# A change to a kernel

A Trainium2 kernel in raw Bass. Each change is traced through the code before it is run; then its result is given, and at the end why.

## The kernel

This version passes the check below. Parts that the changes do not touch are left out, as marked.

~~~python
from contextlib import ExitStack
import concourse.bass as bass
from concourse import mybir
F32 = mybir.dt.float32
BF16 = mybir.dt.bfloat16
F16 = mybir.dt.float16
I32 = mybir.dt.int32
ALU = mybir.AluOpType
ACT = mybir.ActivationFunctionType
AX = mybir.AxisListType
P = 128
HEADS = 8
DK = 16
RELS = 4
TYPES = 3
STEPS = 16
SLOTS = 4
BIG = 1.0e30
WIN = 8
CHUNK = 16
STRIDE = 8
PAIRS = 56
# ... lines 23 to 27 left out
SUMW = P + HEADS
ROWW = P + 2 * HEADS + 1
class Chain:
    def __init__(self, eng, sem):
        self.eng, self.sem, self.base, self.n = eng, sem, 0, 0
    def then(self, ins):
        ins.then_inc(self.sem, 1)
        self.n += 1
        self.eng.wait_ge(self.sem, self.base + self.n)
# ... lines 37 to 44 left out
    def leave(self, rounds):
        assert self.n == self.per, (self.n, self.per)
        self.base, self.n = self.start + rounds * self.per, 0
def gnn_kernel(nc, x, src, dst, edge_type, node_type, Wk, bk, Wq, bq, Wv, bv, Wa, ba, rel_pri, rel_att,
               rel_msg, skip, ln_g, ln_b, eps, W1, b1, g1, be1, W2, b2, g2, be2, out):
    N = x.shape[0]
    E = src.shape[0]
    NB = -(-N // P)
    LASTN = N - (NB - 1) * P
    NT = -(-E // P)
    TAIL = NT * P - E
    SG = -(-(NT + NB - 1) // P)
    S = SG * P
    ROUNDS = S // STEPS
    ENTRIES = 2 * S
    LG = ENTRIES // P
    MERGES = 13
    MR = 2 * -(-(LG + NB - 1) // (2 * MERGES))
    PADNODE = NB * P - 1
    EC = 7
    assert NB % EC == 0 and NB % 2 == 1 and PADNODE >= N and TAIL > 0 and ROUNDS % SLOTS == 0 and SG > 2
    assert 2 * STEPS * SLOTS == P
    NPAD = NB * P
    NCONST = 49
    NW = NPAD // WIN
    WC = NB * WIN
    AG = -(-(NT + NW - 1) // P)
    AROUNDS = 4 * -(-(NT + NW - 1) // (4 * STRIDE))
    ASTEPS = AROUNDS * STRIDE
    ARING = 4 * STRIDE
    NCHUNK = -(-NT // CHUNK)
    NV = PAIRS * -(-(NW + NCHUNK - 1) // PAIRS)
    AGROUPS = NV // PAIRS
    HALFI = AG * P // 2
    assert AG * P - P < ASTEPS <= AG * P and HALFI <= 2048 and NW + NCHUNK - 1 <= NV and AGROUPS % 2 == 0
    assert PAIRS * WIN <= 512 and NV % (2 * STRIDE) == 0 and CHUNK * P <= 2048 and STRIDE == 8 and NV <= 1024
    FULLE = [d for d in range(64, 4000) if E % d == 0][0]
    dram = nc.dram_tensor
    dst_p = dram("dst_p", (NT, P), I32).ap()
    src_p = dram("src_p", (NT, P), I32).ap()
    typ_p = dram("typ_p", (NT, P), I32).ap()
    sorted_d = dram("sorted_d", (NT * P, 3), I32).ap()
    kvtab = dram("kvtab", (NPAD * RELS, 2 * P), F32).ap()
    rec_d = dram("rec_d", (ROUNDS + 1, P, REC), F32).ap()
    reset_d = dram("reset_d", (S, P), F32).ap()
# ... lines 90 to 99 stand in the diff
            return ctx.enter_context(nc.sbuf_tensor(name, shape, dt))[:, :]
        sems = {}
        def sem(name):
            if name not in sems:
                sems[name] = ctx.enter_context(nc.semaphore(name))
            return sems[name]
        psum = ctx.enter_context(nc.psum_tensor("psum", [P, 8 * 512], F32))[:, :]
        bank = [psum[:, i * 512:(i + 1) * 512] for i in range(8)]
        A2 = LG * ROWW
        A3 = A2 + NB * (SUMW + 1)
        AR = max(10 * S, SLOTS * STEPS * 2 * P, A3 + ENTRIES, A3 + EC * (SUMW + P))
        QW = max(NB * 3 * P, 2 * NPAD + 6 * EC * P, 4 * ENTRIES)
        arena = sb("arena", [P, AR])
        X = sb("X", [P, NB * P])
        acc_s = sb("acc", [P, max(NB * SUMW, NPAD + TYPES * P)])
        Qsplit = sb("Qsplit", [P, QW], BF16)
        blks = sb("blks", [1, SLOTS * STEPS], I32)
        work = sb("work", [P, PAIRS * WC // 2 + 186])
        taken = [0]
        def part(n):
            taken[0] += n
            assert taken[0] <= work.shape[1]
            return work[:, taken[0] - n:taken[0]]
# ... lines 123 to 162 left out
        keyslot = sb("keyslot", [P, 2 * ARING])
        ungate = sb("ungate", [P, NB])
        def W(i):
            return arena[:, i * S:(i + 1) * S]
# ... lines 167 to 171 left out
        assert NB <= P and SG * (NB - 1) <= S
# ... lines 173 to 179 left out
        one_lo, one_hi, one_loT = W(7)[:, 0:P], acc_s[:, 0:NB], acc_s[:, P:2 * P]
        row_i, row_f = acc_s[:, 2 * P:3 * P].bitcast(I32), acc_s[:, 3 * P:4 * P]
# ... lines 182 to 186 left out
        types_i = acc_s[0:TYPES, 0:NPAD].bitcast(I32)
        onehot3 = acc_s[0:TYPES, 0:NPAD]
        acc = acc_s[:, 0:NB * SUMW]
# ... lines 190 to 197 left out
        Wq_s = acc_s[:, NPAD:NPAD + TYPES * P]
        types_s = hotT.bitcast(F32)[0:TYPES, 0:EC * P]
        RECS = 4
# ... lines 201 to 207 left out
        kv_slot = [arena[:, u * STEPS * 2 * P:(u + 1) * STEPS * 2 * P] for u in range(SLOTS)]
        xg_slot = [arena[:, u * STEPS * P:(u + 1) * STEPS * P] for u in range(SLOTS)]
# ... lines 210 to 220 left out
        assert A2 <= STEPS * 2 * P
        assert 2 * MERGES * P <= 2 * STEPS * P and MERGES <= 15
        plist = arena[:, 0:A2]
        pl = plist.rearrange("p (g c) -> p g c", c=ROWW)
        acc2 = arena[:, A2:A3]
# ... lines 226 to 229 left out
        seg2 = arena[0:HEADS, A3:A3 + ENTRIES]
# ... lines 231 to 236 left out
        assert 4 * MS + LG <= 512
# ... lines 238 to 242 left out
        mcount = arena[0:1, A3:A3 + MS * (LG - 1)]
        assert A3 + max(ENTRIES, MS * (LG - 1)) <= AR and ENTRIES + 1 <= 2 * STEPS * P and 2 * ENTRIES <= Qf.shape[1]
# ... lines 245 to 254 left out
        assert OUTS * EW <= 2 * STEPS * P and 16 * EC <= min(stat.shape[1], P)
        fin = arena[:, A3:A3 + EC * SUMW]
        kept, aggr = (arena[:, A3 + EC * SUMW + j * EW:A3 + EC * SUMW + (j + 1) * EW] for j in range(2))
        types_n = arena[0:TYPES, A3 + EC * SUMW + 2 * EW:A3 + EC * SUMW + 3 * EW]
        keep = ntype_f
        NR = NB // EC
        HALF = 3
        assert A3 + EC * SUMW + 3 * EW <= AR
        itw = acc_s[:, 0:HALFI].bitcast(F16)
# ... lines 264 to 273 stand in the diff
        EDGES = AG * P
        dst_rows = work[:, spare:spare + EDGES].bitcast(I32)
        src_rows = arena[:, AR - EDGES:AR].bitcast(I32)
        win_key, low_key = arena[:, 0:EDGES], arena[:, EDGES:2 * EDGES]
        A0 = 2 * EDGES
        pair_hot = [arena[:, A0 + u * WC // 2:A0 + (u + 1) * WC // 2].bitcast(F16) for u in range(ARING)]
        low_hot = [hot[:, u * P // 2:(u + 1) * P // 2].bitcast(F16) for u in range(ARING)]
        key_tmp = [arena[:, A0 + j * 512:A0 + (j + 1) * 512] for j in range(6)]
        key_out = [[arena[:, A0 + (6 + 2 * u + j) * 512:A0 + (7 + 2 * u + j) * 512] for j in range(2)] for u in range(2)]
# ... lines 283 to 302 stand in the diff
        y1 = Qf[:, 0:NPAD]
        y2 = arena[:, SLOTS * STEPS * P:SLOTS * STEPS * P + NPAD]
        CH = [(c, min(c + 512, NPAD)) for c in range(0, NPAD, 512)]
        assert NPAD + 3 * EW <= Qf.shape[1] and SLOTS * STEPS * P + NPAD <= AR
# ... lines 307 to 309 left out
            return a.rearrange("p (b c) -> p b c", c=w)
        def spread(a, n):
            return a.unsqueeze(2).to_broadcast([a.shape[0], a.shape[1], n])
        def load_regs(engine, row, top):
# ... lines 314 to 323 stand in the diff
                             a.rearrange("(a b) -> a b", a=FULLE)).then_inc(sem("edges_copied"), 16)
            sp.wait_ge(sem("tails_set"), 3)
            for p, t in ((dst_p, tail_d), (src_p, tail_z), (typ_p, tail_z)):
                flat = p.rearrange("t e -> (t e)")
                sp.dma_start(flat[E:NT * P].unsqueeze(0), t[:, 0:TAIL]).then_inc(sem("edges_copied"), 16)
# ... lines 329 to 333 left out
            sp.dma_start(order_b[P - 1:P, 0:NT - 1], flat[1 + (P - 1) * NT:NT * P].unsqueeze(0)).then_inc(sem("order_loaded"), 16)
            sp.wait_ge(sem("order_checked"), 1)
            unsorted = sp.value_load(unsorted_i[:, :])
            with sp.If(unsorted > 0):
                with sp.Fori(0, NT) as t:
                    sp.wait_ge(sem("tile_counted"), t + 1)
                    sp.dma_start(edge3[:, 0:1], dst_p[bass.ds(t, 1), :].rearrange("o e -> e o")).then_inc(sem("count_loaded"), 16)
                with sp.Fori(0, NT) as t:
# ... lines 342 to 345 left out
                    sp.dma_start(row_i, dst_p[bass.ds(t, 1), :].to_broadcast([P, P])).then_inc(sem("place_loaded"), 16)
# ... lines 347 to 353 left out
            sp.dma_start(tile_last[:, 0:whole],
                         dst_p[0:whole * P, P - 1:P].rearrange("(g p) o -> p (g o)", p=P)).then_inc(sem("plan_moved"), 16)
            sp.dma_start(tile_last[0:NT - 1 - whole * P, whole:whole + 1],
                         dst_p[whole * P:NT - 1, P - 1:P]).then_inc(sem("plan_moved"), 16)
            sp.dma_start(chunk_last[0:NCHUNK - 1, :],
                         dst_p[CHUNK - 1:(NCHUNK - 1) * CHUNK:CHUNK, P - 1:P]).then_inc(sem("plan_moved"), 16)
# ... lines 360 to 371 left out
            with sp.Fori(0, NK // 2) as i:
# ... lines 373 to 388 left out
            def load_round(k, u):
                load_blks(k, u, "blk_loaded")
                sp.dma_start(rec_slot[u], rec_d[bass.ds(k, 1)].rearrange("o e c -> (o e) c")).then_inc(sem(f"rec_loaded{u}"), 16)
                sp.dma_start(reset_slot[u][:, 0:P], reset_d[bass.ds(k * STEPS, STEPS), :].unsqueeze(1)
                             .to_broadcast([STEPS, HEADS, P])).then_inc(sem(f"reset_loaded{u}"), 16)
# ... lines 394 to 404 left out
                        load_round(u, u)
            for g in range(max(SG - 2, 0), SG):
                free_records(g)
            sp.wait_ge(sem("pad_set"), 1)
# ... lines 409 to 416 stand in the diff
                sp.dma_start(list_d[bass.ds(k * 2 * STEPS, 2 * STEPS), :],
                             listed[0:2 * STEPS, u * ROWW:(u + 1) * ROWW]).then_inc(sem("list_stored"), 16)
                sp.wait_ge(sem("list_stored"), 16 * (k + 1))
            store_list(0, 0)
            with sp.Fori(0, ROUNDS // SLOTS - 1) as i:
# ... lines 422 to 432 left out
            for u in range(2, SLOTS + 1):
                store_list(ROUNDS - SLOTS + u, u % SLOTS)
            sp.dma_start(pl[:, LG - 1:LG], listed_rows[:, LG - 1:LG]).then_inc(sem("list_loaded"), 16)
# ... lines 436 to 461 stand in the diff
                sp.wait_ge(sem(f"adj_stored{u}"), 16 * (NV // (2 * STRIDE)) + 1)
            def load_adjacency(g, u):
                sp.dma_start(adj_s[u], adj_d[:, bass.ds(g * (PAIRS * WC), PAIRS * WC)]).then_inc(sem(f"adj_loaded{u}"), 16)
# ... lines 465 to 467 left out
            with sp.Fori(0, AGROUPS // 2 - 1) as i:
# ... lines 469 to 475 left out
                sp.wait_ge(sem("out_made"), c + 1)
                store_out(c * EC, EC if c < NB // EC - 1 else EC - 1, c)
            sp.dma_start(out[NK * P:N, :], X[0:LASTN, NK * P:NB * P]).then_inc(sem("out_stored"), 16)
# ... lines 479 to 484 stand in the diff
            pool.iota(misc_i[:, SG:SG + 1], [[0, 1]], base=0, channel_multiplier=1).then_inc(made, 1)
            pool.wait_ge(sem("order_checked"), 1)
            unsorted = pool.value_load(unsorted_i[:, :])
            with pool.If(unsorted > 0):
                pool.sem_inc(sem("tile_free"), 1)
                with pool.Fori(0, NT) as t:
# ... lines 491 to 496 left out
            def gather(to, table, idx):
                return pool.indirect_dma_start(to, None, table, bass.IndirectOffsetOnAxis(ap=idx, axis=0))
# ... lines 499 to 514 left out
            with pool.Fori(1, ROUNDS // SLOTS) as i:
# ... lines 516 to 524 left out
            for g in range(AG):
                for to, table in ((dst_rows, dst_p), (src_rows, src_p)):
                    gather(to[:, g * P:(g + 1) * P], table, edge_tile[:, g:g + 1]).then_inc(sem("pairs_gathered"), 16)
# ... lines 528 to 530 left out
            with pool.Fori(0, NR) as i:
                link.enter(i, 8)
                pool.wait_ge(sem("fin_used"), i + 1)
                then(g_.tensor_tensor(f3, blocks(acc, i, SUMW), spread(keep[:, bass.ds(i * EC, EC)], SUMW), ALU.mult))
                g_.tensor_tensor(f3, f3, blocks(acc2, i, AW)[:, :, 0:SUMW], ALU.add).then_inc(sem("fin_made"), 1)
                pool.wait_ge(sem("kept_used"), i + 1)
                then(g_.tensor_tensor(k3, blocks(X, i), spread(ungate[:, bass.ds(i * EC, EC)], P), ALU.mult))
                pool.sem_inc(sem("kept_made"), 1)
                pool.wait_ge(sem("gelu_done"), i + 1)
                for lo, n in ((0, HALF), (HALF, EC - HALF)):
                    for t in range(TYPES):
                        then(g_.tensor_tensor(by_block(hm[:, t * EW:(t + 1) * EW])[:, lo:lo + n], h3[:, lo:lo + n],
# ... lines 543 to 548 stand in the diff
                return act.activation(to, of, ACT.Copy, **kw)
            cst = sem("consts_loaded")
            for s_, w in ((Wk_s, Wk), (Wq_s, Wq), (Wv_s, Wv), (Wa_s, Wa)):
                act.dma_start(s_.rearrange("i (t o) -> i t o", t=TYPES), w.rearrange("t i o -> i t o")).then_inc(cst, 16)
# ... lines 553 to 556 left out
            for j, b in enumerate((b1, g1, be1, b2, g2, be2)):
                act.dma_start(cols[:, j:j + 1], b.unsqueeze(1)).then_inc(cst, 16)
# ... lines 559 to 571 left out
            act.dma_start(ntype_i[0:LASTN, NK:NB], node_type[NK * P:N].unsqueeze(1)).then_inc(cst, 16)
            act.wait_ge(sem("consts_loaded"), 16 * NCONST)
            act.activation(skip_s, skip_s, ACT.Sigmoid).then_inc(sem("skip_gated"), 1)
            def copy_xmT(b, u):
                act.wait_ge(sem("xm_turned"), b + 1)
                copy(xmT[u], bank[u][:, 0:384]).then_inc(sem("xmT_copied"), 1)
            def copy_kvT(b, u):
                act.wait_ge(sem("qkv_made"), b + 1)
                copy(kvT[u], bank[2 + u][:, 0:256]).then_inc(sem("kvT_copied"), 1)
            def copy_tabk(b, u):
                act.wait_ge(sem("tab_made"), b + 1)
                act.wait_ge(sem("tab_free"), b + 1)
                copy(tab_s[u].rearrange("p (r c) -> p r c", r=RELS)[:, :, 0:P],
# ... lines 585 to 588 left out
            with act.Fori(0, NK // 2 - 1) as i:
# ... lines 590 to 600 left out
            for g in range(SG):
                act.wait_ge(sem("reca_turned"), g + 1)
                act.wait_ge(sem("recs_free"), g + 1)
                copy(rec_s[g % RECS].rearrange("e (k c s) -> e c k s", c=7, s=STEPS)[:, C_KEY:C_HEAD + 1],
                     bank[g % 2 * 2].rearrange("e (c k s) -> e c k s", c=4, s=STEPS)).then_inc(sem("reca_copied"), 1)
            def copy_hotT(k, half):
                act.wait_ge(sem("hot_turned"), 2 * k + half + 1)
                copy(hotT[:, half * 1024:(half + 1) * 1024], bank[3].bitcast(BF16)).then_inc(sem("hotT_copied"), 1)
            def copy_list(k, u):
                act.wait_ge(sem("ends_summed"), k + 1)
                copy(listed[0:2 * STEPS, u * ROWW:(u + 1) * ROWW],
# ... lines 612 to 615 left out
            with act.Fori(0, ROUNDS // SLOTS) as i:
# ... lines 617 to 624 left out
            for w, to in ((0, mT), (1, keyT)):
                for c in range(-(-LG // 4)):
                    n = min(LG - 4 * c, 4) * P
                    act.wait_ge(sem("list_turned"), w * (-(-LG // 4)) + c + 1)
                    copy(to[:, c * 512:c * 512 + n], bank[c][0:HEADS, 0:n]).then_inc(sem("list_taken"), 1)
# ... lines 630 to 635 left out
            def copy_hmT(i, js):
                for j in js:
                    act.wait_ge(sem("hm_turned"), EC * i + j + 1)
                    copy(hmT[:, j * 384:(j + 1) * 384], bank[6 + j % 2][:, 0:384]).then_inc(sem("hmT_copied"), 1)
# ... lines 640 to 644 left out
            if NR > 1:
                with act.Fori(0, NR - 1) as i:
# ... lines 647 to 653 left out
            for c, (lo, hi) in enumerate(CH):
                act.wait_ge(sem("x1_turned"), c + 1)
                copy(aggT[:, lo:hi], bank[c % 8][:, 0:hi - lo], scale=cols[:, 7:8]).then_inc(sem("agg_begun"), 1)
            for b in range(-(-AG // 4)):
                n = min(AG - 4 * b, 4) * P
# ... lines 659 to 672 stand in the diff
                for c, (lo, hi) in enumerate(CH):
                    act.wait_ge(sem("lin_made"), m * len(CH) + c + 1)
                    act.activation(y[:, lo:hi], bank[c % 8][:, 0:hi - lo], ACT.Identity,
                                   bias=cols[:, 3 * m:3 * m + 1]).then_inc(sem("lin_copied"), 1)
# ... lines 677 to 679 left out
                for lo, hi in CH:
                    act.activation(y[:, lo:hi], y[:, lo:hi], ACT.Relu, bias=stat[:, 3:4],
                                   scale=stat[:, 2:3]).then_inc(sem("relu_done"), 1)
# ... lines 683 to 687 left out
            for c in range(NR):
# ... lines 689 to 692 left out
                for b in range(EC):
                    last = act.activation(X[:, (c * EC + b) * P:(c * EC + b + 1) * P], out_r[c % OUTS][:, b * P:(b + 1) * P],
                                          ACT.Identity, bias=st[:, 2 * b:2 * b + 1], scale=st[:, 2 * b + 1:2 * b + 2])
                last.then_inc(sem("out_made"), 1)
        @block.tensor
        def _(pe):
            mm, turn = nc.tensor.matmul, nc.tensor.transpose
            PE_ = mybir.EngineType.PE
            pe.wait_ge(sem("descents_counted"), 1)
            mm(bank[0][0:1, 0:1], before_f[:, 0:1], ones_f[:, 0:1], start=True, stop=True).then_inc(sem("descents_summed"), 1)
            pe.wait_ge(sem("order_checked"), 1)
            unsorted = pe.value_load(unsorted_i[:, :])
            with pe.If(unsorted > 0):
                with pe.Fori(0, NT) as t:
                    pe.wait_ge(sem("digits_hot"), t + 1)
                    mm(bank[0][:, 0:NB], one_lo, one_hi, start=True, stop=True).then_inc(sem("count_made"), 1)
                pe.wait_ge(sem("counts_made"), 1)
                mm(bank[0][:, 0:NB], earlier, counts, start=True, stop=True)
                mm(bank[0][:, 128:128 + NB], ones_f, counts, start=True, stop=True).then_inc(sem("prefix_made"), 1)
                with pe.Fori(0, NT) as t:
# ... lines 713 to 715 left out
                    mm(bank[0][:, 0:NB], one_loT, nextp, start=True, stop=True)
                    mm(bank[0][:, 128:128 + NB], one_lo, one_hi, start=True, stop=True).then_inc(sem("base_made"), 1)
            pe.wait_ge(sem("last_made"), 1)
            for c in range(-(-NT // 512)):
                n = min(NT - c * 512, 512)
                mm(bank[c][0:NB, 0:n], ones1[:, 0:NB], last_row[:, c * 512:c * 512 + n],
                   start=True, stop=True).then_inc(sem("last_spread"), 1)
            pe.wait_ge(sem("starts_made"), 1)
            mm(bank[4][:, 0:NB], ones_f[0:NB, :], diag, start=True, stop=True).then_inc(sem("starts_spread"), 1)
# ... lines 725 to 729 left out
            def make_qkv(b, u):
# ... lines 731 to 733 left out
                for j, w in enumerate((Wk_s, Wv_s)):
                    o = bank[2 + u][:, j * P:(j + 1) * P]
                    for t in range(TYPES):
                        mm(o, w[:, t * P:(t + 1) * P], xmT[u][:, t * P:(t + 1) * P], start=(t == 0), stop=False)
                    mm(o, bias3[:, j * P:(j + 1) * P], hot3, start=False, stop=True)
                o = bank[2 + u][:, 2 * P:3 * P]
                for t in range(TYPES):
                    mm(o, xmT[u][:, t * P:(t + 1) * P], Wq_s[:, t * P:(t + 1) * P], start=(t == 0), stop=False)
                mm(o, hot3, bias3[:, 2 * P:3 * P], start=False, stop=True).then_inc(sem("qkv_made"), 1)
            def make_tab(b, u):
                pe.wait_ge(sem("tabv_copied"), b + 1)
                pe.wait_ge(sem("kvT_copied"), b + 1)
                mm(bank[4 + u], kvT[u][:, 0:P], relk, start=True, stop=True)
                mm(bank[6 + u], kvT[u][:, P:2 * P], relv, start=True, stop=True).then_inc(sem("tab_made"), 1)
# ... lines 748 to 752 left out
            with pe.Fori(0, NK // 2 - 1) as i:
# ... lines 754 to 826 left out
            regs = load_regs(PE_, blk_slot[0][:, 0:12], NB - 1)
# ... lines 828 to 842 left out
            with pe.Fori(0, ROUNDS // SLOTS) as i:
                for u in range(SLOTS):
# ... lines 845 to 847 left out
                    regs = [None] * 12 + list(load_regs(PE_, blk_slot[u][:, 12:16], NB - 1))
                    pe.wait_ge(sem("q_used"), 4 * k + 1)
                    spread_q(k, 3, regs)
# ... lines 851 to 862 left out
                    regs = load_regs(PE_, blk_slot[(u + 1) % SLOTS][:, 0:12], NB - 1)
                    for q, used in ((0, 4), (1, 2), (2, 3)):
                        pe.wait_ge(sem("q_used"), 4 * k + used)
                        spread_q(k + 1, q, regs)
# ... lines 867 to 872 left out
            for w, of in ((0, mval), (1, key8)):
                for c in range(nc4):
                    if w:
                        pe.wait_ge(sem("list_taken"), c + 1)
                    for g in range(4 * c, min(4 * c + 4, LG)):
                        last = turn(bank[c][0:HEADS, g % 4 * P:(g % 4 + 1) * P], of[:, g * HEADS:(g + 1) * HEADS], ident)
# ... lines 879 to 889 left out
            mm(bank[4][:, 0:MS], ones1, mblk_f, start=True, stop=True).then_inc(sem("att_turned"), 1)
            with pe.Fori(0, MR // 2) as i:
                for par in range(2):
                    r = 2 * i + par
                    regs = load_regs(PE_, mtile_i[:, bass.ds(r * MERGES, MERGES)], LG - 1)
                    pe.wait_ge(sem("macc_done"), MERGES * r + 1)
                    for j in range(MERGES):
                        pe.wait_ge(sem("mhot_made"), MERGES * r + j + 1)
                        mm(bank[2 + j // 3][:, j % 3 * AW:(j % 3 + 1) * AW],
                           hot[:, (par * MERGES + j) * P:(par * MERGES + j + 1) * P],
                           plist[:, bass.ds(regs[j] * ROWW, AW)], start=True, stop=True).then_inc(sem("msum_made"), 1)
            with pe.Fori(0, NR) as i:
                pe.wait_ge(sem("types_made"), i + 1)
                pe.wait_ge(sem("trans_used"), i + 1)
                for j in range(EC + 1):
# ... lines 905 to 913 left out
                    if j > 0:
                        pe.wait_ge(sem("hmT_copied"), EC * i + j)
                        o = bank[(j - 1) // 4][:, (j - 1) % 4 * P:((j - 1) % 4 + 1) * P]
                        for t in range(TYPES):
                            mm(o, hmT[:, ((j - 1) * TYPES + t) * P:((j - 1) * TYPES + t + 1) * P],
                               Wa_s[:, t * P:(t + 1) * P], start=(t == 0), stop=False)
                        last = mm(o, types_s[:, (j - 1) * P:j * P], bias3[:, 3 * P:4 * P], start=False, stop=True)
                last.then_inc(sem("trans_made"), 1)
                pe.wait_ge(sem("gains_used"), i + 1)
                for j in range(EC):
                    last = mm(bank[2 + j // 2][:, j % 2 * 256:j % 2 * 256 + 256], types_n[:, j * P:(j + 1) * P],
# ... lines 925 to 934 left out
            for b in range(-(-AG // 4)):
                pe.wait_ge(sem("keys_hot"), b + 1)
                if b >= 2:
                    pe.wait_ge(sem("keys_copied"), 2 * (b - 1))
                for j in range(2):
# ... lines 940 to 961 stand in the diff
                    pe.wait_ge(sem(f"adj_loaded{u}"), 16 * (i + 1))
                    pe.wait_ge(sem("agg_done"), (g + 1) * PAIRS)
                    a3 = adj_s[u].rearrange("p (w c) -> p w c", c=WC)
                    o = bank[u][:, 0:PAIRS * WIN].rearrange("p (w d) -> p w d", d=WIN)
                    for hi in range(NB):
                        if hi % EC == 0:
                            pe.wait_ge(sem("x1_split"), hi // EC + 1)
                        for part_ in range(3):
                            last = mm(o, x1s[:, (hi * 3 + part_) * P:(hi * 3 + part_ + 1) * P], a3[:, :, hi * WIN:(hi + 1) * WIN],
                                      start=(hi == 0 and part_ == 0), stop=(hi == NB - 1 and part_ == 2))
                    last.then_inc(sem("group_made"), 1)
            pe.wait_ge(sem("agg_done"), NV + 2 * PAIRS)
            for m, of in ((0, aggT), (1, y1)):
                for c, (lo, hi) in enumerate(CH):
# ... lines 976 to 979 left out
                    mm(bank[c % 8][:, 0:hi - lo], W12[:, m * P:(m + 1) * P], of[:, lo:hi],
# ... lines 981 to 990 left out
        def _(dve):
# ... lines 992 to 994 left out
            DVE_ = mybir.EngineType.DVE
# ... lines 996 to 1024 left out
            unsorted = dve.value_load(unsorted_i[:, :])
            srt_link = Chain(dve, sem("sort_chain"))
            then_s = srt_link.then
            def digit_hots():
                then_s(v.tensor_scalar(digits_i[:, 0:1], edge3[:, 0:1], P - 1, None, ALU.bitwise_and))
                then_s(v.tensor_scalar(digits_i[:, 1:2], edge3[:, 0:1], 7, None, ALU.arith_shift_right))
# ... lines 1031 to 1033 left out
            with dve.If(unsorted > 0):
# ... lines 1035 to 1038 left out
                with dve.Fori(0, NT) as t:
# ... lines 1040 to 1086 left out
            v.tensor_scalar(diag, ident[0:NB, 0:NB], small[0:NB, 0:1], None, ALU.mult).then_inc(sem("starts_made"), 1)
# ... lines 1088 to 1155 left out
            def heads_and_ends(g):
# ... lines 1157 to 1160 left out
                v.tensor_tensor(w[3], w[5], w[9], ALU.mult)
                v.tensor_scalar(w[1], w[5], W(5)[:, bass.ds(g * P, 1)], None, ALU.is_equal)
                then(v.tensor_scalar(w[2], w[5], W(5)[:, bass.ds(g * P + P - 1, 1)], None, ALU.is_equal))
                then(v.scalar_tensor_tensor(w[2], w[1], 0.0, w[2], ALU.is_equal, ALU.mult))
                v.tensor_tensor(w[2], w[2], w[0], ALU.mult)
                then(v.tensor_tensor(w[1], w[1], w[0], ALU.mult))
            def table_loop(first, count, arrays):
                with dve.Fori(0, count) as i:
# ... lines 1169 to 1202 left out
            v.tensor_scalar(blkT, bank[4][0:SG, 0:P], float(NB - 1), None, ALU.min).then_inc(sem("blk_made"), 1)
            for g in range(SG):
                dve.wait_ge(sem("recb_turned"), g + 1)
                dve.wait_ge(sem("recs_free"), g + 1)
                to = rec_s[g % RECS].rearrange("e (k c s) -> e c k s", c=7, s=STEPS)
                of = bank[g % 2 * 2 + 1][:, 0:3 * P].rearrange("e (c k s) -> e c k s", c=3, s=STEPS)
                v.tensor_copy(to[:, C_HEADKEY], of[:, 0])
                v.tensor_copy(to[:, C_KVROW].bitcast(I32), of[:, 1])
                v.tensor_copy(to[:, C_SRC].bitcast(I32), of[:, 2]).then_inc(sem("recb_copied"), 1)
            dve.wait_ge(sem("plan_moved"), 48)
            for g in range(AG):
                v.tensor_scalar(itw[:, g * P:(g + 1) * P], iota_f, float(g * P - HALFI), None, ALU.add)
            v.tensor_scalar(tile_last, tile_last, 3, None, ALU.arith_shift_right)
            then(v.tensor_scalar(chunk_last, chunk_last, 3, None, ALU.arith_shift_right))
# ... lines 1217 to 1220 left out
            v.tensor_scalar(first_f, first_f, float(1 - HALFI), None, ALU.add)
            then(v.tensor_scalar(reach_f, reach_f, float(1 - HALFI), None, ALU.add))
# ... lines 1223 to 1234 left out
            for g in range(AG):
                last = v.tensor_scalar(wide[:, g:g + 1], tile_f[:, g:g + 1], -1.0, float(g * P), ALU.mult, ALU.add)
# ... lines 1237 to 1239 left out
            then(v.tensor_scalar(chunk_i.bitcast(I32), edge_tile, 4, None, ALU.arith_shift_right))
            then(v.tensor_copy(virtual, chunk_i.bitcast(I32)))
            v.tensor_scalar(window8, wide, float(WIN), None, ALU.mult)
            then(v.tensor_tensor(virtual, virtual, wide, ALU.add))
            then(v.tensor_scalar(wide, virtual, float(-HALFI), None, ALU.add))
            for g in range(AG):
                if g >= 2:
                    dve.wait_ge(sem("counts_used"), SG + g)
                v.tensor_scalar(cmp[g % 2][:, 0:NV], itw[:, 0:NV], wide[:, g:g + 1], None, ALU.is_ge).then_inc(sem("counts_hot"), 1)
            dve.wait_ge(sem("counts_used"), SG + AG)
            v.tensor_scalar(cmp[1][0:NCHUNK - 1, 0:NV], itw[0:NCHUNK - 1, 0:NV], first_f[0:NCHUNK - 1], None,
                            ALU.is_ge).then_inc(sem("counts_hot"), 1)
# ... lines 1252 to 1277 stand in the diff
                v.tensor_tensor(hot[:, (par * STEPS + 4 * q) * P:(par * STEPS + 4 * q + 4) * P]
                                .rearrange("e (t n) -> e t n", n=P),
                                iota_f.unsqueeze(1).to_broadcast([P, 4, P]), spread(key, P),
                                ALU.is_equal).then_inc(made, 1)
# ... lines 1282 to 1292 left out
            def add_sums(k, ts, regs):
                for t in ts:
# ... lines 1295 to 1297 left out
                    a = acc[:, bass.ds(regs[t] * SUMW, SUMW)]
# ... lines 1299 to 1301 left out
            with dve.Fori(0, ROUNDS // SLOTS) as i:
                for u in range(SLOTS):
                    k = SLOTS * i + u
                    regs = load_regs(DVE_, blk_slot[u - 1], NB - 1)
# ... lines 1306 to 1308 left out
                    def product(q):
                        dve.wait_ge(sem("q_spread"), 4 * k + q + 1)
                        v.tensor_tensor(pr[q % 2].rearrange("e (t c) -> e t c", c=P), kv3[:, 4 * q:4 * q + 4, 0:P],
                                        bank[Q_BANK[q]].rearrange("e (t c) -> e t c", c=P),
                                        ALU.mult).then_inc(sem("q_used"), 1)
# ... lines 1314 to 1323 left out
                    add_sums(k, (0,), regs)
                    head_sums(2)
                    add_sums(k, (1,), regs)
                    dve.wait_ge(sem("att_made"), 4 * k + 2)
                    product(3)
                    add_sums(k, (2,), regs)
                    head_sums(3)
                    add_sums(k, (3, 4), regs)
# ... lines 1332 to 1335 left out
                    add_sums(k, (5, 6), regs)
# ... lines 1337 to 1339 left out
                    add_sums(k, (7, 8), regs)
# ... lines 1341 to 1346 left out
                    add_sums(k, (9,), regs)
                    for q in range(4):
                        dve.wait_ge(sem("sum_made"), STEPS * k + 4 * q + 4)
                        one_hot_quad((u + 1) % 2, (u + 1) % SLOTS, q, sem("hot_made"))
                        add_sums(k, ((10,), (11,), (12,), ())[q], regs)
# ... lines 1352 to 1355 left out
                    add_sums(k, (13,), regs)
                    dve.wait_ge(sem("exp_done"), k + 1)
                    w3 = weight.rearrange("e (t h) -> e t h", h=HEADS)
                    v.tensor_tensor(rows3[:, :, M_MAX:M_MAX + HEADS],
                                    bank[2][:, 2 * P:3 * P].rearrange("e (t h) -> e t h", h=HEADS),
                                    spread(rec_col(u, C_HEAD), HEADS), ALU.mult)
                    v.tensor_copy(rows3[:, :, M_EXP:M_EXP + HEADS], w3)
                    dve.wait_ge(sem(f"blk_loaded{u}"), 16 * (i + 1))
                    for q in range(4):
                        tt = slice(4 * q, 4 * q + 4)
                        v.tensor_tensor(rows3[:, tt, 0:P].rearrange("e t (h d) -> e t h d", d=DK),
                                        kv3[:, tt, P:2 * P].rearrange("e t (h d) -> e t h d", d=DK),
                                        w3[:, tt].unsqueeze(3).to_broadcast([P, 4, HEADS, DK]),
                                        ALU.mult).then_inc(sem("msg_ready"), 1)
# ... lines 1370 to 1538 left out
            dve.wait_ge(sem("keys_copied"), 2 * -(-AG // 4))
            dve.sem_inc(sem("pair_summed"), ARING)
            dve.sem_inc(sem("pairs_hot"), 1)
            with dve.Fori(0, AROUNDS // 4) as i:
# ... lines 1543 to 1546 left out
                for u in range(4):
                    k = 4 * i + u
                    dve.wait_ge(sem("pair_summed"), STRIDE * k + STRIDE)
# ... lines 1550 to 1566 left out
            with dve.Fori(0, AGROUPS // 2) as i:
                for u in range(2):
                    g = 2 * i + u
                    dve.wait_ge(sem("group_made"), g + 1)
                    for q in range(PAIRS // STRIDE):
                        regs = load_regs(DVE_, column_i[:, bass.ds(g * PAIRS + q * STRIDE, STRIDE)], NPAD - WIN)
# ... lines 1573 to 1612 left out
            def output_scales(c):
# ... lines 1614 to 1617 left out
                v.scalar_tensor_tensor(mean, mean, -1.0, root, ALU.mult, ALU.mult).then_inc(sem("scales_made"), 1)
# ... lines 1619 to 1642 left out
~~~

## The check

Each version is built for the chip and then run in the instruction-level simulator with its race detector on. The run must end, and the outputs must be finite and agree with the reference within bounds. A version can fail by a data race, a semaphore race, a deadlock, NaN or inf, wrong values, a read of memory that it has not written, or a refusal by the build. The simulator fills memory that was never written with NaN and refuses most reads of bytes that still belong to an earlier tile. The race detector takes semaphore waits and drains, with what follows from them, as order. Queue order serves between TensorE's matmuls and transposes, except in the row-tile case below; on another engine it does not order a compute instruction's write after an earlier compute instruction's read, whatever the distance. It also counts as data races, when nothing orders them, two engines on one PSUM bank and 32-partition quadrant, reads included; two matmuls from different row tiles of one tiling mode into one bank and quadrant; and two Pool instructions in which different Q7 cores both read or both write the same 16 partitions, the cores being counted from each operand's start partition. A wait on an engine's compute instruction covers its earlier compute instructions. Most reads of SBUF or PSUM bytes last written under another tensor's name are refused, padding included.

## Change 1, to the kernel above

~~~diff
--- before.py
+++ after.py
@@ -90,10 +90,9 @@
     blk_d = dram("blk_d", (ROUNDS + 1, STEPS), I32).ap()
     list_d = dram("list_d", (2 * STEPS + ENTRIES, ROWW), F32).ap()
     adj_d = dram("adj_d", (P, NV * WC), F16).ap()
-    region_d = dram("region_d", (AG, P), I32).ap()
-    clear_d = dram("clear_d", (1, AG * P + 1), I32).ap()
+    banks_d = dram("banks_d", (AG, P // STRIDE), I32).ap()
     room_d = dram("room_d", (AG, P // STRIDE), I32).ap()
-    finished_d = dram("finished_d", (1, NV), I32).ap()
+    finished_d = dram("finished_d", (1, NV // 2), I32).ap()
     column_d = dram("column_d", (1, NV), I32).ap()
     with ExitStack() as ctx:
         def sb(name, shape, dt=F32):
@@ -264,10 +263,11 @@
         cmp = [acc_s[:, (u + 1) * HALFI:(u + 2) * HALFI].bitcast(BF16) for u in range(2)]
         plan = acc_s[:, 3 * HALFI:5 * HALFI]
         turned = acc_s[0:AG, 3 * HALFI:3 * HALFI + P].bitcast(I32)
-        turned2 = acc_s[0:AG, 3 * HALFI + P:3 * HALFI + 2 * P].bitcast(I32)
+        turned_f = acc_s[0:AG, 3 * HALFI + P:3 * HALFI + 2 * P]
         room_t = acc_s[0:AG, 3 * HALFI + 2 * P:3 * HALFI + 2 * P + P // STRIDE].bitcast(I32)
-        clear0 = acc_s[0:1, 3 * HALFI + 3 * P - 1:3 * HALFI + 3 * P].bitcast(I32)
-        finished_r = acc_s[0:1, 3 * HALFI + 3 * P:3 * HALFI + 3 * P + NV].bitcast(I32)
+        banks_f, banks_t = (acc_s[0:AG, 3 * HALFI + 2 * P + j * P // STRIDE:3 * HALFI + 2 * P + (j + 1) * P // STRIDE] for j in (1, 2))
+        banks_t = banks_t.bitcast(I32)
+        finished_r = acc_s[0:1, 3 * HALFI + 3 * P:3 * HALFI + 3 * P + NV // 2].bitcast(I32)
         column_r = acc_s[0:1, 3 * HALFI + 3 * P + NV:3 * HALFI + 3 * P + 2 * NV].bitcast(I32)
         chunk_f = acc_s[0:1, 2 * HALFI:2 * HALFI + NV]
         assert 3 * P + 2 * NV <= 2 * HALFI and (NW - 1) * WIN >= N and 5 * HALFI <= acc_s.shape[1] and NCHUNK - 1 <= P
@@ -283,20 +283,16 @@
         A1 = A0 + max(ARING * WC // 2, 10 * 512)
         iota_w = arena[:, A1:A1 + WC // 2].bitcast(F16)
         iota_l = arena[:, A1 + WC // 2:A1 + WC // 2 + P // 2].bitcast(F16)
-        WK = ARING * P // 2 + STRIDE * WC
         A2_ = A1 + WC // 2 + P // 2
-        region_i = arena[0:1, A2_:A2_ + ASTEPS].bitcast(I32)
-        room_i = arena[0:1, A2_ + ASTEPS:A2_ + ASTEPS + AROUNDS].bitcast(I32)
-        clear_i = work[0:1, WK:WK + ASTEPS].bitcast(I32)
-        column_i = arena[0:1, A2_ + ASTEPS + AROUNDS:A2_ + ASTEPS + AROUNDS + NV].bitcast(I32)
-        finished_i = arena[0:1, A2_ + ASTEPS + AROUNDS + NV:A2_ + ASTEPS + AROUNDS + 2 * NV].bitcast(I32)
-        assert WK + ASTEPS <= work.shape[1]
+        banks_i, room_i = (arena[0:1, A2_ + j * AROUNDS:A2_ + (j + 1) * AROUNDS].bitcast(I32) for j in range(2))
+        column_i = arena[0:1, A2_ + 2 * AROUNDS:A2_ + 2 * AROUNDS + NV].bitcast(I32)
+        finished_i = arena[0:1, A2_ + 2 * AROUNDS + NV:A2_ + 2 * AROUNDS + NV + NV // 2].bitcast(I32)
         adj_stage = [work[:, ARING * P // 2 + u * STRIDE * WC // 2:ARING * P // 2 + (u + 1) * STRIDE * WC // 2].bitcast(F16)
                      for u in range(2)]
         adj_s = [a[:, 0:PAIRS * WC // 2].bitcast(F16) for a in (work, arena)]
         x1s = Qsplit[:, 0:NB * 3 * P]
         left = [arena[:, u * EC * P:(u + 1) * EC * P] for u in range(2)]
-        assert A2_ + ASTEPS + AROUNDS + 2 * NV <= AR and 2 * EC * P <= 2 * EDGES
+        assert A2_ + 2 * AROUNDS + 2 * NV <= AR and 2 * EC * P <= 2 * EDGES
         assert ARING * P // 2 + STRIDE * WC <= 2 * STEPS * P + STEPS * ROWW and spare + EDGES <= work.shape[1]
         assert A2_ >= PAIRS * WC // 2
         aggT = acc_s[:, 0:NPAD]
@@ -314,10 +310,13 @@
             return nc.values_load_multi_w_load_instructions(
                 row, engines=(engine,), min_val=0, max_val=top,
                 skip_runtime_bounds_check_because="the schedule is clamped")[1]
+        def load_counts(engine, row, low, top):
+            return nc.values_load_multi_w_load_instructions(row, engines=(engine,), min_val=low, max_val=top)[1]
         ctx.enter_context(nc.allow_non_contiguous_dma(reason="a few columns of the inputs, once"))
         block = ctx.enter_context(nc.Block())
         @block.sync
         def _(sp):
+            SP_ = mybir.EngineType.SP
             for name, a, p in (("dst", dst, dst_p), ("src", src, src_p), ("typ", edge_type, typ_p)):
                 flat = p.rearrange("t e -> (t e)")
                 sp.dma_start(flat[0:E].rearrange("(a b) -> a b", a=FULLE),
@@ -409,8 +408,7 @@
             sp.dma_start(rec_d[ROUNDS], pad_s).then_inc(sem("rec_stored"), 16)
             sp.wait_ge(sem("rec_stored"), 32)
             sp.wait_ge(sem("counts_hot"), SG + AG + 3)
-            for to, of in ((region_d, turned), (clear_d[:, 1:].rearrange("o (g p) -> (o g) p", p=P), turned2),
-                           (clear_d[:, 0:1], clear0), (room_d, room_t), (finished_d, finished_r), (column_d, column_r)):
+            for to, of in ((banks_d, banks_t), (room_d, room_t), (finished_d, finished_r), (column_d, column_r)):
                 sp.dma_start(to, of).then_inc(sem("plan_moved"), 16)
             def store_list(k, u):
                 sp.wait_ge(sem("list_copied"), k + 1)
@@ -436,26 +434,26 @@
             sp.wait_ge(sem("keys_made"), 4)
             sp.dma_start(types2_i[:, 0:N], node_type.partition_broadcast(TYPES)).then_inc(sem("types_loaded"), 16)
             sp.wait_ge(sem("keys_copied"), 2 * -(-AG // 4))
-            for to, of, n in ((region_i, region_d, ASTEPS), (clear_i, clear_d, ASTEPS), (room_i, room_d, AROUNDS),
-                              (finished_i, finished_d, NV), (column_i, column_d, NV)):
+            for to, of, n in ((banks_i, banks_d, AROUNDS), (room_i, room_d, AROUNDS), (finished_i, finished_d, NV // 2),
+                              (column_i, column_d, NV)):
                 sp.dma_start(to, of.rearrange("a b -> (a b)")[0:n].unsqueeze(0)).then_inc(sem("plan_moved"), 16)
-            sp.wait_ge(sem("plan_moved"), 224)
-            def signal_windows(i):
-                for j in range(STRIDE):
-                    steps = sp.value_load(finished_i[:, bass.ds(i * STRIDE + j, 1)], min_val=1, max_val=ARING + ASTEPS)
-                    sp.wait_ge(sem("pair_summed"), steps)
-                    sp.sem_inc(sem("window_done"), 1)
+            sp.wait_ge(sem("plan_moved"), 176)
+            def signal_pairs(steps):
+                for n in steps:
+                    sp.wait_ge(sem("pair_summed"), n)
+                    sp.sem_inc(sem("windows_done"), 1)
             def store_windows(i, u):
-                sp.wait_ge(sem("window_taken"), STRIDE * i + STRIDE + 8)
+                sp.wait_ge(sem("windows_taken"), 4 * i + 8)
                 sp.dma_start(adj_d[:, bass.ds(i * (STRIDE * WC), STRIDE * WC)], adj_stage[u]).then_inc(sem(f"adj_stored{u}"), 16)
             for u in range(2):
                 sp.sem_inc(sem(f"adj_stored{u}"), 1)
-            signal_windows(0)
+            signal_pairs(load_counts(SP_, finished_i[:, 0:4], 1, ARING + ASTEPS))
             with sp.Fori(0, NV // (2 * STRIDE) - 1) as i:
+                steps = load_counts(SP_, finished_i[:, bass.ds(i * 8 + 4, 8)], 1, ARING + ASTEPS)
                 for u in range(2):
-                    signal_windows(2 * i + u + 1)
+                    signal_pairs(steps[4 * u:4 * u + 4])
                     store_windows(2 * i + u, u)
-            signal_windows(NV // STRIDE - 1)
+            signal_pairs(load_counts(SP_, finished_i[:, NV // 2 - 4:NV // 2], 1, ARING + ASTEPS))
             store_windows(NV // STRIDE - 2, 0)
             store_windows(NV // STRIDE - 1, 1)
             for u in range(2):
@@ -479,6 +477,7 @@
             sp.wait_ge(sem("out_stored"), 16 * (NB // EC + 1))
         @block.gpsimd
         def _(pool):
+            POOL_ = mybir.EngineType.Pool
             made = sem("patterns_made")
             pool.iota(iota_i, [[1, P]], base=0, channel_multiplier=0).then_inc(made, 1)
             pool.iota(misc_i[:, 0:SG], [[P, SG]], base=0, channel_multiplier=1).then_inc(made, 1)
@@ -543,6 +542,11 @@
                                               spread(tmask[:, bass.ds(i * EC + t * NB + lo, n)], P), ALU.mult))
                     pool.sem_inc(sem("hm_made"), 1)
             link.leave(NR)
+            pool.wait_ge(sem("plan_moved"), 176)
+            with pool.Fori(0, AROUNDS // 4) as i:
+                for n in load_counts(POOL_, room_i[:, bass.ds(i * 4, 4)], 1, NV // 2 + 4):
+                    pool.wait_ge(sem("windows_taken"), n)
+                    pool.sem_inc(sem("round_has_room"), 1)
         @block.scalar
         def _(act):
             def copy(to, of, **kw):
@@ -659,14 +663,22 @@
                 act.wait_ge(sem("keys_turned"), b + 1)
                 for j, to in enumerate((win_key, low_key)):
                     copy(to[:, b * 512:b * 512 + n], bank[2 * (b % 2) + j][:, 0:n]).then_inc(sem("keys_copied"), 1)
-            act.sem_inc(sem("window_taken"), 8)
+            def two_banks(j):
+                return psum[:, 1024 * j:1024 * j + 1024].rearrange("p (w c) -> p w c", c=512)[:, :, 0:WC]
+            def zero_banks(j):
+                copy(two_banks(j), iota_w.unsqueeze(1).to_broadcast([P, 2, WC]), scale=0.0).then_inc(sem("windows_taken"), 1)
+            act.wait_ge(sem("keys_copied"), 2 * -(-AG // 4))
+            for j in range(4):
+                zero_banks(j)
             with act.Fori(0, NV // (2 * STRIDE)) as i:
                 for u in range(2):
                     act.wait_ge(sem(f"adj_stored{u}"), 16 * i + 1)
-                    for j in range(STRIDE):
-                        w = (2 * i + u) * STRIDE + j
-                        act.wait_ge(sem("window_done"), w + 1)
-                        copy(adj_stage[u][:, j * WC:(j + 1) * WC], bank[j][:, 0:WC]).then_inc(sem("window_taken"), 1)
+                    for j in range(4):
+                        act.wait_ge(sem("windows_done"), (2 * i + u) * 4 + j + 1)
+                        copy(adj_stage[u][:, 2 * j * WC:(2 * j + 2) * WC].rearrange("p (w c) -> p w c", c=WC),
+                             two_banks(j)).then_inc(sem("windows_copied"), 1)
+                        act.wait_ge(sem("windows_copied"), (2 * i + u) * 4 + j + 1)
+                        zero_banks(j)
             act.wait_ge(sem("x1_split"), NB // EC)
             copy(X, X, scale=2.0).then_inc(sem("agg_begun"), 1)
             for m, y in ((0, y1), (1, y2)):
@@ -940,22 +952,18 @@
                     for g in range(min(AG - 4 * b, 4)):
                         last = turn(bank[2 * (b % 2) + j][:, g * P:(g + 1) * P], key_out[b % 2][j][:, g * P:(g + 1) * P], ident)
                 last.then_inc(sem("keys_turned"), 1)
-            pe.wait_ge(sem("plan_moved"), 224)
+            pe.wait_ge(sem("plan_moved"), 176)
             with pe.Fori(0, AROUNDS // 4) as i:
+                regs = load_regs(PE_, banks_i[:, bass.ds(i * 4, 4)], 8 ** STRIDE - 1)
                 for u in range(4):
                     k = 4 * i + u
-                    regs = load_regs(PE_, region_i[:, bass.ds(k * STRIDE, STRIDE)], 7 * 512)
-                    clear = load_regs(PE_, clear_i[:, bass.ds(k * STRIDE, STRIDE)], 7 * 512 + WC)
-                    room = pe.value_load(room_i[:, bass.ds(k, 1)], min_val=1, max_val=NV + 8)
-                    pe.wait_ge(sem("window_taken"), room)
+                    pe.wait_ge(sem("round_has_room"), k + 1)
                     for j in range(STRIDE):
                         if j % 4 == 0:
                             pe.wait_ge(sem("pairs_hot"), 2 * k + j // 4 + 2)
-                        mm(psum[:, bass.ds(clear[j], 1)], low_hot[u * STRIDE + j], pair_hot[u * STRIDE + j][:, 0:1], start=True,
-                           stop=True, skip_group_check=True)
-                        mm(psum[:, bass.ds(regs[j], WC)], low_hot[u * STRIDE + j], pair_hot[u * STRIDE + j], start=False,
-                           stop=True, skip_group_check=True).then_inc(sem("pair_summed"), 1)
-            pe.wait_ge(sem("window_taken"), NV + 8)
+                        mm(psum[:, bass.ds((regs[u] >> 3 * j & 7) * 512, WC)], low_hot[u * STRIDE + j], pair_hot[u * STRIDE + j],
+                           start=False, stop=True, skip_group_check=True).then_inc(sem("pair_summed"), 1)
+            pe.wait_ge(sem("windows_taken"), NV // 2 + 4)
             with pe.Fori(0, AGROUPS // 2) as i:
                 for u in range(2):
                     g = 2 * i + u
@@ -1252,26 +1260,25 @@
             dve.wait_ge(sem("counts_used"), SG + AG + 2)
             for j in range(2):
                 cut_ = slice(j * NV // 2, (j + 1) * NV // 2)
-                v.tensor_scalar(finished_r[:, cut_], bank[6 + j][0:1, 0:NV // 2], float(ARING), None, ALU.add)
+                v.tensor_scalar(finished_r[:, j * NV // 4:(j + 1) * NV // 4], bank[6 + j][0:1, 1:NV // 2:2], float(ARING), None,
+                                ALU.add)
                 last = v.scalar_tensor_tensor(chunk_f[:, cut_], itw[0:1, cut_], float(HALFI), bank[j][0:1, 0:NV // 2],
                                               ALU.add, ALU.subtract)
             then(last)
             then(v.tensor_scalar(chunk_f, chunk_f, float(NW - 1), float(WIN), ALU.min, ALU.mult))
             v.tensor_copy(column_r, chunk_f)
             dve.wait_ge(sem("counts_used"), SG + AG + 3)
-            v.memset(clear0, WC)
-            v.tensor_scalar(room_t, bank[2][0:AG, STRIDE - 2:P:STRIDE], 2.0, None, ALU.add)
-            v.tensor_copy(turned, bank[2][0:AG, 0:P])
-            then(v.tensor_scalar(turned2, bank[2][0:AG, 0:P], 1.0, None, ALU.add))
-            for a in (turned, turned2):
-                last = v.tensor_scalar(a, a, 7, None, ALU.bitwise_and)
-            then(last)
-            for a in (turned, turned2):
-                last = v.tensor_scalar(a, a, 9, None, ALU.logical_shift_left)
-            then(last)
-            then(v.tensor_scalar(turned2, turned2, WC, None, ALU.add))
+            then(v.tensor_copy(turned, bank[2][0:AG, 0:P]))
+            then(v.tensor_scalar(room_t, turned[:, STRIDE - 1:P:STRIDE], 1, None, ALU.arith_shift_right))
+            then(v.tensor_scalar(turned, turned, 7, None, ALU.bitwise_and))
+            v.tensor_scalar(room_t, room_t, 1, None, ALU.add)
+            then(v.tensor_copy(turned_f, turned))
+            then(v.tensor_copy(banks_f, turned_f[:, STRIDE - 1:P:STRIDE]))
+            for j in range(STRIDE - 2, -1, -1):
+                then(v.scalar_tensor_tensor(banks_f, banks_f, 8.0, turned_f[:, j:P:STRIDE], ALU.mult, ALU.add))
+            then(v.tensor_copy(banks_t, banks_f))
             dve.sem_inc(sem("counts_hot"), 1)
-            dve.wait_ge(sem("plan_moved"), 144)
+            dve.wait_ge(sem("plan_moved"), 112)
             v.memset(acc, 0.0).then_inc(sem("acc_done"), RING)
             def one_hot_quad(par, u, q, made):
                 key = rec_col(u, C_KEY)[:, 4 * q:4 * q + 4]
~~~

### Trace

1. The diff, hunk by hunk.
- DRAM: `region_d` and `clear_d` go, `banks_d` (AG,16) comes, `finished_d` halves.
- SBUF plan views in `acc_s`: `turned2` becomes `turned_f`; `clear0` goes; `banks_f` and `banks_t` are new.
- Arena rows: `banks_i`, `room_i`, `column_i`, `finished_i` from A2_.
- `load_counts` and engine constants are added.
- SP: four plan stores and four loads; `plan_moved` 112 and 176; `signal_pairs` and `windows_done`; stores wait `windows_taken`.
- Pool: new loop turns `room_i` into `round_has_room`.
- ACT: zeroes banks in pairs, copies pairs, increments `windows_copied` and `windows_taken`.
- PE: the clearing matmul goes; every matmul has `start=False`; banks are unpacked from one packed register.
- DVE: computes room, packed banks and finished counts.

2. DMA counts. DVE first waits for 48, then 4 stores give 48+64=112, matching `plan_moved` 112. Four loads add 64, giving 176, which PE, Pool and SP await. These close.

3. Plan space. Within `acc_s` after 3·HALFI: `turned` takes 0..128, `turned_f` 128..256, `room_t` 256..272, `banks_f` 272..288, `banks_t` 288..304, `finished_r` from 384 for NV/2, `column_r` from 384+NV. Nothing overlaps. The arena assert counts 2·AROUNDS+2·NV, above the 2·AROUNDS+1.5·NV used.

4. Packing. `banks_f` starts with step 7 and folds `*8 + turned_f[j]` for j=6..0, so bank j sits at bit 3j. The maximum is 8^8-1=16777215, below 2^24, exact in fp32. `regs[u] >> 3 * j & 7` parses as (r >> 3j) & 7. The dependent DVE steps go through `then`; `room_t + 1` is unchained, but later chained waits cover it before `counts_hot`.

5. Does dropping `start=True` give wrong sums? The Trainium skill (PSUM) states that zeroed data with no `first_mm` is right whether the bit adds or overwrites. `zero_banks` covers columns 0..WC of both banks, and the matmuls write exactly WC columns. The zero source is finite `iota_w`; its writer is in left-out lines. `windows_copied` orders each zeroing after its copy.

6. Counts at the ends. ACT's first four zeroings give `windows_taken`=4; zeroing pair p brings it to 5+p. Store i awaits 4i+8: for i=0, pairs 0..3 give 8. The end value is NV/2+4, which PE awaits before aggregation. `finished_r` takes odd windows, `1:NV//2:2`, NV/4 per half, so each signal covers both windows of a pair. These close.

7. Initial zeroing against earlier users of the banks. ACT has passed the last `keys_turned`, so PE's earlier writes and DVE's work before `keys_hot` are covered. No collision appears in the printed lines.

8. Room. PE asks `round_has_room` k+1 before all eight steps of a round. Pool gives it when `windows_taken` reaches (v7>>1)+1, v7 being the window of step 7. Pair q=v7>>1 uses banks 2(q%4) and the next, so pair q-4 must be zeroed: 5+(q-4)=q+1. The number matches the bank reuse.

9. Can that pair depend on this same round? `virtual` is chunk plus window, and `wide` is step minus tile. A step advances either, so v rises by at most 1. Take a round where every step opens a window, v0=v7-7.
- v7 odd, say 15: v0=8, q=7, needed pair 3 is windows 6 and 7. Both are finished earlier, so it closes.
- v7 even, say 14: v0=7, q=7, needed pair 3 is windows 6 and 7. Window 7 receives its last sum at step 0 of this very round.
In the second case PE waits on Pool, Pool on ACT's zeroing, ACT on `windows_done`, SP on a `pair_summed` count that includes step 0, and PE has not issued step 0. That is a cycle. Eight consecutive windows span five pairs, and PSUM holds four.

10. The old code on the same round: room was v6+2 windows, so window v6-7=v0-1 had to be taken. That was always finished earlier; per-window granularity had no cycle.

11. Do such rounds occur? In the body, windows with two or more tiles break the run. At the end, `tile_f` can reach only the last tile, since `tile_last` has NT-1 entries. From there every step advances the window: real pad windows (`(NW-1)*WIN >= N` gives at least one), then the padding up to ASTEPS, a multiple of 32. Lines 1237-1239 could clamp `wide` and are left out. But printed `cmp` counts all AG·P steps, while `finished` is bounded by ARING+ASTEPS; a clamp would push the last counts to AG·P whenever ASTEPS is smaller. That points to an unclamped tail.

12. Parity in the tail. There v = s-(NT-1)+(NCHUNK-1), so at s=8k+7 the parity is that of 7+NCHUNK-NT. Sizes are not printed, but the asserts narrow them: NB=7 and 21 fail `5 * HALFI` against `3 * P + 2 * NV`; 63 makes NV exceed 1024; 35 or 49 remain. For NB=49, NV=896 and AG is 18 to 20. A trial size of E=200000 satisfies the asserts that involve it: NT=1563, NCHUNK=98, ASTEPS=2368, AG=19. Then s=2367 has v=902, even, and room 452, equal to the allowed NV/2+4. Round 2360..2367 has v=895..902, q=451, and needs pair 447, windows 894 and 895, while 895 is summed at step 2360. It hangs. With an odd parity instead, the tail would run through.

13. Weighing. Counts, packing, space and PSUM zeroing all close. The open fault is the circular wait, which depends on tail parity and on a full round of eight fresh windows. Both are likely at plausible sizes, so the forecast is a hang in the adjacency rounds. If the parity were odd, the riskiest access would be the `start=False` sum onto a freshly zeroed bank, closed by `round_has_room`.

Verdict before the run: it deadlocks (chance of passing: 36 in 100).

### Result

The version deadlocked.

~~~text
DeadlockException: Deadlock detected!
simulate(): machine quiescent with 7 timeline(s) still parked — deadlock:
  Core 0: PL waits for ACT, ACT waits for SP, SP waits for PE, PE waits for PL.
  The program has branches, so an instruction said to be still to come may never run.
  Core 0: PL is stuck at I-1588 (EventSemaphore): windows_taken (Sem156) is 444 and must be >= 445. ACT I-1984 (Activation, kernel.py:553) adds 1 on each pass of its loop, and ACT is stuck in that loop at I-1982; 7 more instructions would add to it.
  Core 0: ACT is stuck at I-1982 (Activation, kernel.py:553): windows_done (Sem155) is 440 and must be >= 441. SP I-570 (EventSemaphore, just after kernel.py:314) adds 1 on each pass of its loop, and SP is stuck in that loop at I-590; 11 more instructions would add to it.
  Core 0: SP is stuck at I-590 (EventSemaphore, just after kernel.py:447): pair_summed (Sem154) is 2424 and must be >= 2425. PE I-5627 (Matmult, kernel.py:964) adds 1 on each pass of its loop, and PE is stuck in that loop at I-12182; 31 more instructions would add to it.
  Core 0: PE is stuck at I-12182 (FusedRegOps, just before kernel.py:964): round_has_room (Sem180) is 299 and must be >= 300. PL I-1582 (EventSemaphore, just after kernel.py:314) adds 1 on each pass of its loop, and PL is stuck in that loop at I-1588; 3 more instructions would add to it.
  ... the rest is left out
~~~

## Trying a fix

Step 9's even case, in the tail: PE's `round_has_room` 300 gates step 2392 (`pair_summed` 2425, less 32). Pool's `windows_taken` 445 gives v7=888, v0=881; ACT's `windows_done` 441 needs window 881. Granting room per four steps breaks this cycle; the message's remainder is cut.

~~~diff
--- before.py
+++ after.py
@@ -92,5 +92,5 @@
     adj_d = dram("adj_d", (P, NV * WC), F16).ap()
     banks_d = dram("banks_d", (AG, P // STRIDE), I32).ap()
-    room_d = dram("room_d", (AG, P // STRIDE), I32).ap()
+    room_d = dram("room_d", (AG, 2 * P // STRIDE), I32).ap()
     finished_d = dram("finished_d", (1, NV // 2), I32).ap()
     column_d = dram("column_d", (1, NV), I32).ap()
@@ -265,6 +265,6 @@
         turned = acc_s[0:AG, 3 * HALFI:3 * HALFI + P].bitcast(I32)
         turned_f = acc_s[0:AG, 3 * HALFI + P:3 * HALFI + 2 * P]
-        room_t = acc_s[0:AG, 3 * HALFI + 2 * P:3 * HALFI + 2 * P + P // STRIDE].bitcast(I32)
-        banks_f, banks_t = (acc_s[0:AG, 3 * HALFI + 2 * P + j * P // STRIDE:3 * HALFI + 2 * P + (j + 1) * P // STRIDE] for j in (1, 2))
+        room_t = acc_s[0:AG, 3 * HALFI + 2 * P:3 * HALFI + 2 * P + 2 * P // STRIDE].bitcast(I32)
+        banks_f, banks_t = (acc_s[0:AG, 3 * HALFI + 2 * P + j * P // STRIDE:3 * HALFI + 2 * P + (j + 1) * P // STRIDE] for j in (2, 3))
         banks_t = banks_t.bitcast(I32)
         finished_r = acc_s[0:1, 3 * HALFI + 3 * P:3 * HALFI + 3 * P + NV // 2].bitcast(I32)
@@ -285,7 +285,8 @@
         iota_l = arena[:, A1 + WC // 2:A1 + WC // 2 + P // 2].bitcast(F16)
         A2_ = A1 + WC // 2 + P // 2
-        banks_i, room_i = (arena[0:1, A2_ + j * AROUNDS:A2_ + (j + 1) * AROUNDS].bitcast(I32) for j in range(2))
-        column_i = arena[0:1, A2_ + 2 * AROUNDS:A2_ + 2 * AROUNDS + NV].bitcast(I32)
-        finished_i = arena[0:1, A2_ + 2 * AROUNDS + NV:A2_ + 2 * AROUNDS + NV + NV // 2].bitcast(I32)
+        banks_i = arena[0:1, A2_:A2_ + AROUNDS].bitcast(I32)
+        room_i = arena[0:1, A2_ + AROUNDS:A2_ + 3 * AROUNDS].bitcast(I32)
+        column_i = arena[0:1, A2_ + 3 * AROUNDS:A2_ + 3 * AROUNDS + NV].bitcast(I32)
+        finished_i = arena[0:1, A2_ + 3 * AROUNDS + NV:A2_ + 3 * AROUNDS + NV + NV // 2].bitcast(I32)
         adj_stage = [work[:, ARING * P // 2 + u * STRIDE * WC // 2:ARING * P // 2 + (u + 1) * STRIDE * WC // 2].bitcast(F16)
                      for u in range(2)]
@@ -293,5 +294,5 @@
         x1s = Qsplit[:, 0:NB * 3 * P]
         left = [arena[:, u * EC * P:(u + 1) * EC * P] for u in range(2)]
-        assert A2_ + 2 * AROUNDS + 2 * NV <= AR and 2 * EC * P <= 2 * EDGES
+        assert A2_ + 3 * AROUNDS + 2 * NV <= AR and 2 * EC * P <= 2 * EDGES
         assert ARING * P // 2 + STRIDE * WC <= 2 * STEPS * P + STEPS * ROWW and spare + EDGES <= work.shape[1]
         assert A2_ >= PAIRS * WC // 2
@@ -435,5 +436,5 @@
             sp.dma_start(types2_i[:, 0:N], node_type.partition_broadcast(TYPES)).then_inc(sem("types_loaded"), 16)
             sp.wait_ge(sem("keys_copied"), 2 * -(-AG // 4))
-            for to, of, n in ((banks_i, banks_d, AROUNDS), (room_i, room_d, AROUNDS), (finished_i, finished_d, NV // 2),
+            for to, of, n in ((banks_i, banks_d, AROUNDS), (room_i, room_d, 2 * AROUNDS), (finished_i, finished_d, NV // 2),
                               (column_i, column_d, NV)):
                 sp.dma_start(to, of.rearrange("a b -> (a b)")[0:n].unsqueeze(0)).then_inc(sem("plan_moved"), 16)
@@ -544,5 +545,5 @@
             link.leave(NR)
             pool.wait_ge(sem("plan_moved"), 176)
-            with pool.Fori(0, AROUNDS // 4) as i:
+            with pool.Fori(0, AROUNDS // 2) as i:
                 for n in load_counts(POOL_, room_i[:, bass.ds(i * 4, 4)], 1, NV // 2 + 4):
                     pool.wait_ge(sem("windows_taken"), n)
@@ -958,7 +959,7 @@
                 for u in range(4):
                     k = 4 * i + u
-                    pe.wait_ge(sem("round_has_room"), k + 1)
                     for j in range(STRIDE):
                         if j % 4 == 0:
+                            pe.wait_ge(sem("round_has_room"), 2 * k + j // 4 + 1)
                             pe.wait_ge(sem("pairs_hot"), 2 * k + j // 4 + 2)
                         mm(psum[:, bass.ds((regs[u] >> 3 * j & 7) * 512, WC)], low_hot[u * STRIDE + j], pair_hot[u * STRIDE + j],
@@ -1270,5 +1271,5 @@
             dve.wait_ge(sem("counts_used"), SG + AG + 3)
             then(v.tensor_copy(turned, bank[2][0:AG, 0:P]))
-            then(v.tensor_scalar(room_t, turned[:, STRIDE - 1:P:STRIDE], 1, None, ALU.arith_shift_right))
+            then(v.tensor_scalar(room_t, turned[:, STRIDE // 2 - 1:P:STRIDE // 2], 1, None, ALU.arith_shift_right))
             then(v.tensor_scalar(turned, turned, 7, None, ALU.bitwise_and))
             v.tensor_scalar(room_t, room_t, 1, None, ALU.add)
~~~

Four steps reach at most v0+3, so the needed pair, four pairs back, ends no later than window v0-4, already summed. Each half-round therefore waits only on earlier matmuls. `room_t` and `banks_t` end at column 320, before 384; the arena row grows by AROUNDS, less than the removed rows held. DMA counts stay. Round 299 and the aggregation have not yet run, so a hidden fault there remains the main risk. Chance of passing: 87 in 100.

The patched version passed the check.

The run confirms that half-round grants break the cycle; it was not run on a chip. It cures the fault; only the change's single room wait per round is given up. Releasing single windows, as before the change, would also break the cycle, but would take back the pairing. "In the tail" rests on left-out lines. "`windows_taken` 445 gives v7=888" holds only because window 881 is still open: 445 alone allows 889. "2425, less 32" is 2393 sums, the last being step 2392.

## Why change 1 failed

A grant that a queue awaits before a batch must not depend, directly or through other engines, on work of that batch or later work in the same queue. PE's matmuls issue in queue order, so a grant that needs a sum of its own batch cannot come. Before the change, release per window protected these lines: the window awaited lay below the round's first.

A chip would hang too: the debugging page of the Trainium skill names unsatisfiable semaphore waits as a cause of hangs.

The trace in hindsight. The forecast was right, and step 9 decided it with its even case.

False in step 12: "63 makes NV exceed 1024". With one chunk NV is 1008; NB = 63 is still excluded, since then AG is at most 8 and `3 * P + 2 * NV` = 2400 exceeds `2 * HALFI`, at most 1024.

Step 11 rested on left-out lines, about a clamp and about how many steps the counts take in, and step 12 on a guessed E. The message settles the parity: 888 is even. Waiting for pair 440, windows 880 and 881, needs NV of at least 882, while the asserts hold NV to at most 768 for NB = 35, so NB is 49.

If this round lies in an unclamped tail, NT-NCHUNK is 2392-881 = 1511, NT is 1612 and ASTEPS 2400, making round 299 the last; this is likely, not printed. With those sizes v ends at 888, and counts over all AG·P = 2432 steps would ask 2401 or more for windows 889 to 895, which neither the kernel before the change nor the patched version could reach, yet both passed. The counts must then stop at ASTEPS, so step 11's argument against a clamp, that all AG·P steps are counted, does not hold.

The trace named no second fault, and the run of the patched version showed none.

To carry over. When buffers are released in groups while their writer waits once per batch, check, for every alignment of the batch to the groups, that no step of the batch needs a group whose final contribution is made in that same batch or later.
